# A change to a kernel

A Trainium2 kernel in raw Bass. Each change is traced through the code before it is run; then its result is given, and at the end why.

## The inputs

From the reference program:

~~~python
kernel_name = 'mk_sandwich_d1_jaxref_r2_9c4913'
~~~

The reference program's inputs, by name, type and shape:

~~~text
L0_attn_x: float32 [4, 2048, 512]
L0_attn_Wq: float32 [512, 512]
L0_attn_Wk: float32 [512, 512]
L0_attn_Wv: float32 [512, 512]
L0_attn_Wg: float32 [512, 512]
L0_attn_Wb: float32 [512, 512]
L0_attn_Wa: float32 [16, 512]
L0_attn_dt_bias: float32 [16]
L0_attn_A_log: float32 [16]
L0_attn_norm_w: float32 [32]
L0_attn_Wo: float32 [512, 512]
L0_attn_bo: float32 [512]
L0_ffn_col_emb: float32 [16, 512]
L0_ffn_gate_w1: float32 [512, 256]
L0_ffn_gate_b1: float32 [256]
L0_ffn_gate_w2: float32 [256, 16]
L0_ffn_gate_b2: float32 [16]
L0_ffn_W_cols: float32 [16, 512, 128]
L0_ffn_b_cols: float32 [16, 128]
L0_ffn_proj_w: float32 [2048, 512]
L0_ffn_proj_b: float32 [512]
L0_ffn_ln_g: float32 [512]
L0_ffn_ln_b: float32 [512]
~~~

## The kernel

This version passes the check below. Parts that the changes do not touch are left out, as marked.

~~~python
import math
from collections import Counter
from contextlib import ExitStack
import concourse.bass as bass
from concourse import mybir
F32 = mybir.dt.float32
I32 = mybir.dt.int32
U32 = mybir.dt.uint32
ALU = mybir.AluOpType
ACT = mybir.ActivationFunctionType
AX = mybir.AxisListType
B, L, D = 4, 2048, 512
H, DH = 16, 32
P = 128
KD = D // P
# ... lines 16 to 21 left out
C = DH
# ... lines 23 to 25 left out
G = KD * B
NP = 5
E, N = 16, 128
HID = 256
ROWS = B * L
XSW = D + 4
# ... lines 32 to 38 left out
NEG = -1.0e30
WID = [CS - 1 - s for s in range(CS - 1)]
GU = G // 2
NW = 3
# ... lines 43 to 45 left out
TURNS = [
    ("xT", 0), ("xT", 1), ("rms", 0), ("rms", 1), ("logits",), ("qk", 0), ("qk", 1), ("ss", 0), ("qk", 2), ("ss", 1),
    ("G", 0), ("G", 1), ("wo", 0), ("wo", 1), ("rank",), ("ss", 2), ("qk", 3), ("gate", 0), ("ss", 3), ("gate", 1),
# ... lines 49 to 52 left out
READ_BY = dict(xT="xT_ready", qk="q_sq_ready", ss="ss_read", alpha="alpha_read", rms="rms_read", G="eg_ready", wo="wo_read",
               rank="rank_read", gate="gate_read", beta="beta_read", v="v_read", xfT="xfT_ready", hid="h_ready",
               logits="logits_read")
class Chain:
    def __init__(self, eng, sem, s, sent):
        self.eng, self.sem, self.s, self.sent, self.n = eng, sem, s, sent, 0
    def __call__(self, ins, signal=None, behind=0, hold=False):
# ... lines 60 to 66 left out
        ins.then_inc(self.sem, 1)
        if behind is not None:
            self.eng.wait_ge(self.sem, self.n - behind)
    def hold(self, signal, behind=0):
        self.eng.wait_ge(self.s[signal], self.sent[signal] - behind)
def sandwich_kernel(nc, x, w_in, wa, dt_bias, a_log, norm_w, wo, bo, col_emb, gw1, gb1, gw2, gb2,
                    w_cols, b_cols, proj_w, proj_b, ln_g, ln_b,
                    c_sq, c_sel, c_mask, c_iota, c_pad, c_tok, c_row, c_col, out, xs_dram):
    with ExitStack() as ctx:
# ... lines 76 to 79 left out
        def sem(name):
            return ctx.enter_context(nc.semaphore(name))
        squares = sb("squares", [P, 5, P])
        ident, blk1, ucum, ustrict, ones = (squares[:, i, :] for i in range(5))
        mask = sb("mask", [P, C])
        iota = sb("iota", [P, E])
        w_sb = sb("w_sb", [P, KD, NP * D])
        wa_sb = sb("wa_sb", [P, KD, H])
# ... lines 88 to 90 left out
        pb_sb = sb("pb_sb", [P, D])
        minus_pbT = sb("minus_pbT", [P, KD])
        wo_sb = sb("wo_sb", [P, KD, D])
        bo_sb = sb("bo_sb", [P, D])
        gw1_sb = sb("gw1_sb", [P, KD, HID])
        gb1_sb = sb("gb1_sb", [P, HID // P])
        gw2_sb = sb("gw2_sb", [P, HID // P, E])
        gb2_sb = sb("gb2_sb", [P, E])
        ceT = sb("ceT", [P, KD, E])
# ... lines 100 to 107 left out
        xt = sb("xt", [P, TB, D])
        xn = sb("xn", [P, TB, D])
        xT = sb("xT", [P, KD, BT])
# ... lines 111 to 135 left out
        S = sb("S", [P, G, DH])
# ... lines 137 to 140 left out
        y = sb("y", [P, TB, D])
        x1 = sb("x1", [P, TB, D])
        xfw = sb("xfw", [P, TB, XSW])
        xfT = sb("xfT", [P, KD, BT])
# ... lines 145 to 154 left out
        tok0 = sb("tok0", [P, TB])
# ... lines 156 to 160 left out
        ce = qsq[0][0:E, :]
# ... lines 162 to 164 left out
        w_flat = w_sb[:].rearrange("p k n -> p (k n)")
        def side_by_side(flat, at, n, width):
            return [flat[:, at + i * width:at + (i + 1) * width] for i in range(n)]
        def halves(*tiles):
            return [a[:].rearrange("p b d -> p (b d)")[:, n * D:(n + 1) * D] for a in tiles for n in range(2)]
        wc = w_flat[:, 0:E * D].rearrange("p (e k n) -> p e k n", e=E, k=KD)
        wcur = [a.rearrange("p (k n) -> p k n", k=KD) for a in side_by_side(xfT[:].rearrange("p k t -> p (k t)"), 0, 2, D)]
        lg_sb, lb_sb = side_by_side(w_flat, E * D, 2, D)
        pad = w_flat[:, (E + 2) * D:(E + 2) * D + XSW]
        pw = pairs_flat.rearrange("p (e d) -> p e d", e=E)
        xs = side_by_side(wo_sb[:].rearrange("p k n -> p (k n)"), 0, 3, XSW) + [
            a[:].rearrange("p g t -> p (g t)")[:, 0:XSW] for a in (silu[1], oT, ctxT)] + [
            kqd[1][:].rearrange("p g a t -> p (g a t)")[:, 0:XSW], y[:].rearrange("p b d -> p (b d)")[:, 0:XSW]]
        ya = [a[:, n * D:(n + 1) * D] for a in (eg_flat, dec_flat, beta_flat, vT_flat) for n in range(2)]
        z = halves(xt, xn) + [a[:].rearrange(f, k=4)[:, n * D:(n + 1) * D]
                              for a, f in ((xT, "p k t -> p (k t)"), (silu[0], "p (k b) t -> p (k b t)")) for n in range(2)]
        xsT = [a.rearrange("p (k t) -> p k t", k=KD) for a in side_by_side(kq_flat, 0, 2, D)]
        hm = side_by_side(kq_flat, 2 * D, 2, P)
        tb2, tb3 = (a.rearrange("p (e m) -> p e m", e=E) for a in (kq_flat, wo_sb[:].rearrange("p k n -> p (k n)")))
        krow = sb("krow", [P, P])
        col = sb("col", [P, 5, E])
# ... lines 186 to 193 left out
        tb = in_qr(3, E)
        tab = in_qr(2, P, dt=I32)
        cnt = in_qr(E, dt=I32)
        toki = in_qr(MQ, dt=I32)
        bct = in_qr(NM)
        mst = in_qr(2, 6)
        ymv = in_qr(MQ, 2)
        yr = in_qr(MQ)
        zmv = in_qr(MQ, 2)
        zr = in_qr(MQ)
        znm = in_qr(MQ)
        work = [ps(f"work{i}", [P, 512]) for i in range(NW)]
        kkq = ps("kkq", [P, G, 2, C])
        u = ps("u", [P, G, 2, C])
        uk, uq = u[:, :, 0, :], u[:, :, 1, :]
        su = ps("su", [P, G, DH])
        kkq_flat = kkq[:].rearrange("p g a t -> p (g a t)")
# ... lines 211 to 219 stand in the diff
            v_full beta_full gate_full v_read beta_read beta_ready vb_free gate_read gate_ready gate_used
            pr_ready Ak_ready kkq_full A_ready kt_ready kd_ready kqd_ready
            uk_full uq_free corr_full delT_ready S_ready su_full Sd_ready o_full
            o_sq_ready rms_full rms_read o_r_ready ctx_raw ctx_ready wo_full wo_read zn_ready
            xf_ready xfT_full xfT_ready c_ready hid_full h_ready logits_full logits_read lg_ready sig_ready d_ready e_ready
            oh_ready rank_full rank_read slot_ready scat_done
            rows_out0 rows_out1 pairs_free0 pairs_free1 pairs_in000 pairs_in001 pairs_in010 pairs_in011 pairs_in100 pairs_in101 pairs_in110 pairs_in111
            ce_sq ce_n ce_T base_ready setup_v setup_a cnt_ready table_ready
            m_t m_xsT m_h m_hm m_y m_ya m_v m_r m_n m_zr m_z m_free m_pad m_w m_bias bias_ready
                        """.split()
        names += [f"m_xs{u}" for u in range(MQ)] + [f"m_add{k}" for k in range(NPR)]
        s = {n: sem(n) for n in names}
        seen, sent = Counter(), Counter()
        def take(eng, name, n=1, free=0, use=""):
# ... lines 234 to 239 stand in the diff
            return a[:, hp * GU:(hp + 1) * GU]
        def flat(a):
            return a.rearrange("p g t -> p (g t)")
        def per_chunk(a):
            return a.rearrange("p (g c t) -> p g c t", g=GU, c=NC)
        pair_rows = nc.dram_tensor("pair_rows", (NC, 2, HP, C, G * CS + ROWGAP), F32, kind="Internal").ap()
        block = ctx.enter_context(nc.Block())
# ... lines 247 to 268 stand in the diff
                    sp.dma_start(xt[bl * T:(bl + 1) * T], x_v[bl, bass.ds(i, 1)].rearrange("i t b d -> (i t) b d"))\
                        .then_inc(s["x_loaded"], 16)
            def write_rows(c):
                take(sp, "Ak_ready")
                sp.dma_start(pair_rows[c][:, :, :, 0:G * CS].rearrange("j h s n -> (h s) j n"), Ak[c][:].rearrange("p j g t -> p j (g t)"))\
                    .then_inc(s[f"rows_out{c}"], 16)
            def fetch_pairs(c, j):
                if not j:
                    take(sp, f"rows_out{c}", 16)
                take(sp, f"pairs_free{j}", free=1)
                for n in range(2):
                    r = slice(PARTS[n], PARTS[n + 1])
                    for h in range(HP):
                        ahead = HP * n + h - OUTSTANDING
                        if ahead >= 0:
                            take(sp, f"pairs_in{j}{ahead // HP}{ahead % 2}", 16)
                        rows = pair_rows[c, j, h, j * CS + PARTS[n]:j * CS + PARTS[n + 1], 0:G * CS]
                        sp.dma_start(pairs[j][DH * h:DH * h + DH, r].rearrange("p s g t -> p s (g t)"),
                                     rows.unsqueeze(0).to_broadcast([DH, PARTS[n + 1] - PARTS[n], G * CS]))\
                            .then_inc(s[f"pairs_in{j}{n}{h % 2}"], 16)
                for odd in range(2):
                    seen[sp, f"pairs_in{j}1{odd}", ""] += 16
            def load_residual(i):
                take(sp, "xf_ready", TB, free=TB)
                take(sp, "store_done", 16 * BL, free=16 * BL)
                for bl in range(BL):
                    sp.dma_start(x1[bl * T:(bl + 1) * T], x_v[bl, bass.ds(i, 1)].rearrange("i t b d -> (i t) b d"))\
                        .then_inc(s["xres_loaded"], 16)
            def store(i):
                take(sp, "x1_ready", TB)
                for bl in range(BL):
                    sp.dma_start(out_v[bl, bass.ds(i, 1)].rearrange("i t b d -> (i t) b d"), x1[bl * T:(bl + 1) * T])\
                        .then_inc(s["store_done"], 16)
            def step(chain, after, ahead, block, following):
                if chain:
                    fetch_pairs(0, 1)
                if after:
                    load_residual(block)
                if chain:
                    write_rows(1)
                    fetch_pairs(1, 0)
                if ahead:
                    load_tokens(following)
                if chain:
                    fetch_pairs(1, 1)
                if after:
                    store(block)
                if ahead:
# ... lines 317 to 322 stand in the diff
                    for read in ("q_sq_ready", "v_read", "beta_ready", "gate_used"):
                        sp.wait_ge(s[read], (4 if read == "q_sq_ready" else 2) * NT)
                    for dst, src in ((pad, c_pad), (lg_sb, ln_g.partition_broadcast(P)), (lb_sb, ln_b.partition_broadcast(P))):
                        sp.dma_start(dst, src).then_inc(s["m_pad"], 16)
                    for e in range(0, E, 4):
                        sp.dma_start(wc[:, e:e + 4].rearrange("p e k n -> p (e k) n"),
                                     w_cols[e:e + 4].rearrange("e (k p) n -> p (e k) n", p=P)).then_inc(s["m_w"], 16)
                    for e in range(E):
                        sp.dma_start(bc[:, e:e + 1], b_cols[e:e + 1].rearrange("e n o -> (e n) o")).then_inc(s["m_bias"], 16)
                if b == NT + 1:
                    for j in range(2):
                        sp.wait_ge(s[f"pairs_free{j}"], 2 * NT)
                        e = j * (E // 2)
                        sp.dma_start(pw[:, e:e + E // 2 - 1], proj_w[e:e + E // 2 - 1].rearrange("e n d -> n e d"))\
                            .then_inc(s["m_w"], 16)
            sp.wait_ge(s["store_done"], 16 * BL * NT)
            sp.wait_ge(s["logits_read"], NT)
            for e in (E // 2 - 1, E - 1):
                sp.dma_start(pw[:, e:e + 1], proj_w[e:e + 1].rearrange("e n d -> n e d")).then_inc(s["m_w"], 16)
            sp.wait_ge(s["m_pad"], 48)
            sp.wait_ge(s["cnt_ready"], 1)
            for e in range(E):
                behind = nc.sync.value_load(cnt[0:1, e:e + 1], min_val=0, max_val=PADROW)
                sp.dma_start(xs_dram[bass.ds(behind, P)], pad).then_inc(s["m_pad"], 16)
            sp.dma_start(xs_dram[PADROW:PADROW + P], pad).then_inc(s["m_pad"], 16)
            sp.wait_ge(s["m_pad"], 48 + 16 * (E + 1))
            sp.wait_ge(s["table_ready"], 1)
            sp.wait_ge(s["scat_done"], 16 * TB * NT)
            for m in range(NM):
                r_m = nc.sync.value_load(tab[0:1, 1, m:m + 1], min_val=0, max_val=PADROW)
                take(sp, "m_free", free=MQ)
                sp.dma_start(xs[m % MQ], xs_dram[bass.ds(r_m, P)]).then_inc(s[f"m_xs{m % MQ}"], 16)
        @block.tensor
        def _(pe):
            holder, uses = {}, Counter()
            def into(*use):
                before = holder.get(BANK[use])
                if before:
                    pe.wait_ge(s[before[0]], before[1])
                uses[use[0]] += HID // P if use[0] == "hid" else 1
# ... lines 363 to 368 stand in the diff
                for f in range(KD):
                    mm = pe.matmul(w[:, half * BT:(half + 1) * BT], w_sb[:, f, j * D + hg * P:j * D + (hg + 1) * P],
                                   xT[:, f, :], start=(f == 0), stop=(f == KD - 1))
                if half:
                    mm.then_inc(s[name + "_full"], 1)
            def squares_sum(n):
                take(pe, "q_sq_ready")
                w = into("ss", n)
                pe.matmul(w, blk1, qsq[n % 2][:], start=True, stop=True).then_inc(s["ss_full"], 1)
            def turn(name, src, n):
                w = into(name, n)
                for half in range(2):
                    f = 2 * n + half
                    for tb in range(TB):
                        mm = pe.transpose(w[:, half * BT + tb * P:half * BT + (tb + 1) * P], src[:, tb, f * P:(f + 1) * P], ident)
                mm.then_inc(s[name + "_full"], 1)
            def on_tiles(product):
                for g in range(G):
# ... lines 387 to 397 left out
                take(pe, "S_ready")
                on_tiles(lambda g, q, q_half: pe.matmul(
                    u[q, g].rearrange("p a t -> p (a t)"), S[q, g, :], kqd[c][q, g].rearrange("p a t -> p (a t)"),
                    start=(g % (G // 2) == 0), stop=True, skip_group_check=True)).then_inc(s["uk_full"], 1)
            def first_half_to_u(c):
                take(pe, "A_ready")
                take(pe, "delT_ready")
                on_tiles(lambda g, q, q_half: pe.matmul(
                    uk[q, g, CS:C], delT[c][q_half, g, :], Ak[c][q_half, 1, g, :],
                    start=False, stop=True, skip_group_check=True)).then_inc(s["corr_full"], 1)
            def chunk_to_outputs(c):
                on_tiles(lambda g, q, q_half: pe.matmul(
                    uq[q, g], delT[c][q, g, :], Aq[c][q, g, :], start=False, stop=True, skip_group_check=True))\
                    .then_inc(s["o_full"], 1)
            def change_state(c):
                take(pe, "delT_ready")
                take(pe, "kd_ready")
# ... lines 415 to 420 stand in the diff
                    mm = pe.matmul(w[:, at:at + H], xT[:, f, tb * P:(tb + 1) * P], wa_sb[:, f, :],
                                   start=(f == 0), stop=(f == KD - 1))
                if tb == TB - 1:
                    mm.then_inc(s["alpha_full"], 1)
            def decays(hp):
                w = into("G", hp)
                for half in range(2):
                    hg = 2 * hp + half
                    for tb in range(TB):
                        mm = pe.matmul(w[:, half * BT + tb * P:half * BT + (tb + 1) * P],
                                       lax[:, tb, hg * HP:(hg + 1) * HP, :].rearrange("p h e -> p (h e)"), ucum,
                                       start=True, stop=True)
                mm.then_inc(s["G_full"], 1)
            def outputs_squares_sum(hp):
                take(pe, "o_sq_ready")
# ... lines 436 to 447 stand in the diff
                        mm = pe.matmul(w[:, n * BT:(n + 1) * BT], gw1_sb[:, f, n * P:(n + 1) * P], xfT[:, f, :],
                                       start=(f == 0), stop=(f == KD - 1))
                mm.then_inc(s["hid_full"], 1)
            def gate_logits(tb):
                if tb == 0:
                    take(pe, "h_ready", HID // P)
                w = bank("logits") if tb else into("logits")
                tok = slice(tb * P, (tb + 1) * P)
                for f in range(KD):
                    pe.matmul(w[:, tb * 2 * E:tb * 2 * E + E], xfT[:, f, tok], ceT[:, f, :],
                              start=(f == 0), stop=(f == KD - 1))
                for n in range(HID // P):
                    mm = pe.matmul(w[:, tb * 2 * E + E:(tb + 1) * 2 * E], hT[n][:, tok], gw2_sb[:, n, :],
                                   start=(n == 0), stop=(n == HID // P - 1))
                if tb == TB - 1:
                    mm.then_inc(s["logits_full"], 1)
            def ranks():
# ... lines 465 to 475 left out
            def step(p, chain, after, ahead, late):
# ... lines 477 to 490 left out
                if ahead:
# ... lines 492 to 494 left out
                    project("qk", 0, 0, 0)
                    project("qk", 0, 0, 1)
                if chain:
                    first_half_to_u(0)
                if ahead:
                    project("qk", 0, 1, 0)
                    project("qk", 0, 1, 1)
                    squares_sum(0)
                    project("qk", 1, 0, 0)
                    project("qk", 1, 0, 1)
# ... lines 505 to 521 left out
                if ahead:
                    squares_sum(2)
                    project("qk", 1, 1, 0)
                    project("qk", 1, 1, 1)
# ... lines 526 to 536 left out
                    key_products(0)
                if ahead:
                    project("beta", 3, 1, 0)
                    project("beta", 3, 1, 1)
                if after:
                    take(pe, "xf_ready", TB)
                    turn("xfT", xfw, 0)
                    turn("xfT", xfw, 1)
                if ahead:
                    project("v", 2, 0, 0)
                    project("v", 2, 0, 1)
                if chain:
                    change_state(1)
                if after:
                    take(pe, "xfT_ready", 2)
                    gate_hidden()
                if chain:
                    chunk_to_outputs(1)
# ... lines 555 to 561 stand in the diff
                mm = pe.transpose(work[0][:, k * E:(k + 1) * E], ce[:, k * P:(k + 1) * P], ident[0:E, 0:E])
            for k in range(KD):
                mm = pe.transpose(work[0][:, KD * E + k:KD * E + k + 1], pb_sb[0:1, k * P:(k + 1) * P], ident[0:1, 0:1])
            mm.then_inc(s["ce_T"], 1)
            for b in range(NT + 3):
                step((b + 1) % 2, 1 <= b <= NT, 2 <= b <= NT + 1, b < NT, b >= 3)
            def turn_rows(m):
                u = m % MQ
                take(pe, f"m_xs{u}", 16)
                take(pe, "m_xsT", free=2, use="bank")
                for f in range(KD):
                    mm = pe.transpose(m_tp[m % 2][:, f * P:(f + 1) * P], xs[u][:, f * P:(f + 1) * P], ident)
                mm.then_inc(s["m_t"], 1)
            def neurons(m):
                take(pe, "m_xsT")
                take(pe, "m_hm", free=2, use="bank")
                for f in range(KD):
                    mm = pe.matmul(m_hp[m % 2], wcur[m % 2][:, f, :], xsT[m % 2][:, f, :],
                                   start=(f == 0), stop=(f == KD - 1))
                mm.then_inc(s["m_h"], 1)
            def columns_result(m, e):
                take(pe, "m_hm")
                take(pe, "m_ya", free=2)
                pe.matmul(m_yp[m % 2], hm[m % 2], pw[:, bass.ds(e, 1), :].rearrange("p e d -> p (e d)"), start=True, stop=True)\
                    .then_inc(s["m_y"], 1)
            pe.wait_ge(s["m_w"], 16 * (E // 4 + 4))
            pe.wait_ge(s["table_ready"], 1)
# ... lines 589 to 597 left out
        def _(act):
# ... lines 599 to 603 left out
            def norm_tokens(dst, src, rn, ready):
                for tb in range(TB):
                    link(nc.scalar.activation(dst[:, tb, 0:D], src[:, tb, :], ACT.Identity,
                                              scale=rn[:, 0, tb:tb + 1], bias=rn[:, 1, tb:tb + 1]), ready)
            def by_column(dst, src, scale, behind=1):
                for tb in range(TB):
                    link(nc.scalar.activation(dst[:, tb:tb + 1], src[:, tb:tb + 1], ACT.Identity, scale=scale[:, tb:tb + 1]),
# ... lines 611 to 624 left out
            def length_of_normed(mv, rn):
# ... lines 626 to 628 left out
                link(nc.scalar.activation(n2, n2, ACT.Relu, scale=float(D), bias=minus_tiny[:]))
# ... lines 630 to 637 left out
            def copy_turned(name, dst, n):
                take(act, name + "_full")
                link(nc.scalar.activation(dst[:, 2 * n:2 * n + 2, :].rearrange("p k t -> p (k t)"), bank(name, n), ACT.Copy), name + "_ready")
            def copy_and_square(n):
                j, hp = divmod(n, 2)
                take(act, "qk_full")
                nc.scalar.activation(unit(kq, hp)[:, :, :, 1 - j, :], per_chunk(bank("qk", n)), ACT.Copy)
                link(nc.scalar.activation(qsq[n % 2][:], bank("qk", n), ACT.Square), "q_sq_ready")
# ... lines 646 to 680 left out
            def step(p, chain, after, ahead, late):
# ... lines 682 to 743 left out
                    beta_sigmoid(1)
                if after:
                    copy_turned("xfT", xfT, 0)
                    copy_turned("xfT", xfT, 1)
                if ahead:
                    copy_values(0)
                if after:
                    take(act, "hid_full")
                    for n in range(HID // P):
                        link(nc.scalar.activation(hT[n], bank("hid")[:, n * BT:(n + 1) * BT], ACT.Gelu, bias=gb1_sb[:, n:n + 1]), "h_ready")
                load_ln_exp()
                if chain:
                    copy_outputs(1)
                if ahead:
                    take(act, "gate_used", 2)
                if chain:
                    square_outputs(0)
# ... lines 761 to 767 stand in the diff
            link(nc.scalar.activation(neg_a[:], neg_a[:], ACT.Exp))
            act.sem_inc(s["setup_a"], 1)
            link(nc.scalar.activation(junk[0:E, 0, :], ce, ACT.Square, accum_out=ce_s[:, 0:1]))
            act.sem_inc(s["ce_sq"], 1)
            take(act, "x_mv_ready")
            token_norm(x_rn, x_mv)
            norm_tokens(xn, xt, x_rn, "xn_ready")
            for b in range(NT + 3):
                step((b + 1) % 2, 1 <= b <= NT, 2 <= b <= NT + 1, b < NT, b >= 3)
            nc.scalar.preload_act_table_set("gelu_and_others")
            def column_weights(m, e):
                take(act, "m_h", free=2, use="weights")
                nc.scalar.activation(wcur[m % 2], wc[:, bass.ds(e, 1)].rearrange("p e k n -> p (e k) n"), ACT.Copy)
            def copy_turned_rows(m):
                take(act, "m_t")
                for f in range(KD):
                    ins = nc.scalar.activation(xsT[m % 2][:, f, :], m_tp[m % 2][:, f * P:(f + 1) * P], ACT.Identity,
                                               bias=minus_pbT[:, f:f + 1])
# ... lines 786 to 809 left out
        def _(pool):
            link = Chain(pool, pool_step, s, sent)
            def decay_state(p, c):
                take(pool, "S_ready")
                nc.gpsimd.tensor_tensor(Sd[:], S[:], eg_end[p][:, :, c:c + 1].to_broadcast([P, G, DH]), ALU.mult)\
                    .then_inc(s["Sd_ready"], 1)
            def decay_k_and_q(c):
                link(nc.gpsimd.tensor_tensor(kqd[c][:], kq[:, :, c], eg[:, :, c * C:(c + 1) * C].unsqueeze(2).to_broadcast([P, G, 2, C]),
                                             ALU.mult), "kqd_ready")
            def pairs_times_beta(c, j, parts=(0, 1)):
                for n in parts:
                    take(pool, f"pairs_in{j}{n}0", PAIRS_IN // 2)
                    take(pool, f"pairs_in{j}{n}1", PAIRS_IN // 2)
                    for t0 in range(PARTS[n], PARTS[n + 1]):
                        a = pairs[j][:, t0, :, t0 + 1:CS]
                        t = c * C + j * CS + t0 + 1
                        ins = nc.gpsimd.tensor_tensor(a, a, beta[:, :, t:t + WID[t0]], ALU.mult)
                    ins.then_inc(s["pr_ready"], 1)
            def step(p, chain, after, ahead, late, added):
                if chain:
# ... lines 830 to 832 left out
                    for c in range(NC):
                        take(pool, "kt_ready")
                        link(nc.gpsimd.tensor_tensor(kd[c][:], kd[c][:], dec[:, :, c * C + C - 1:c * C + C].to_broadcast([P, G, C]),
                                                     ALU.mult), "kd_ready")
# ... lines 837 to 839 left out
                if after:
                    for hp in range(2):
                        take(pool, "ctx_raw")
                        nc.gpsimd.tensor_tensor(unit(ctxT, hp), unit(ctxT, hp), unit(silu[1 - p], hp), ALU.mult)\
# ... lines 844 to 846 left out
                if ahead:
                    for hp in range(2):
# ... lines 849 to 852 left out
                        link(nc.gpsimd.tensor_tensor(by_chunk, by_chunk, mask[:].unsqueeze(1).to_broadcast([P, GU * NC, C]), ALU.add),
                             "diff_ready")
                if late:
                    take(pool, "slot_ready")
                    link(nc.gpsimd.tensor_tensor(xfw[:, :, 0:D], xfw[:, :, 0:D], pb_sb[:].unsqueeze(1).to_broadcast([P, TB, D]), ALU.add))
                    for tb in range(TB):
                        nc.gpsimd.indirect_dma_start(
                            xs_dram, bass.IndirectOffsetOnAxis(ap=slot[:, tb:tb + 1].bitcast(U32), axis=0),
                            xfw[:, tb, :], None).then_inc(s["scat_done"], 16)
                if chain:
                    decay_state(p, 1)
                    pairs_times_beta(1, 1, (0,))
                if late:
                    pool.wait_ge(s["scat_done"], added)
                if after:
                    take(pool, "xres_loaded", 16 * BL)
                    for tb in range(TB):
                        take(pool, "zn_ready")
                        link(nc.gpsimd.tensor_tensor(x1[:, tb, :], x1[:, tb, :], y[:, tb, :], ALU.add), "x1_ready")
                if chain:
                    pairs_times_beta(1, 1, (1,))
                if ahead:
                    take(pool, "eg_ready", 2)
                    take(pool, "kq_ready", 4)
# ... lines 877 to 883 stand in the diff
            pool.sem_inc(s["base_ready"], 1)
            for b in range(NT + 3):
                step((b + 1) % 2, 1 <= b <= NT, 2 <= b <= NT + 1, b < NT, b >= 3, 16 * TB * (b - 2))
            def inverse_std(r, mv, k, signal=None, round=0):
                two = slice(2 * k, 2 * k + 2)
                link(nc.gpsimd.tensor_scalar(r[:, two], mv[:, two, 1], 1e-5, None, ALU.add))
                if round:
                    pool.wait_ge(s[f"m_add{k}"], 32 * round)
                link(nc.gpsimd.tensor_tensor(r[:, two], r[:, two], minus_half[:].to_broadcast([P, 2]), ALU.pow), signal)
            def first_std(n):
                k = n % NPR
                take(pool, "m_v")
                inverse_std(yr, ymv, k, "m_r", n // NPR)
                for u in (2 * k, 2 * k + 1):
                    link(nc.gpsimd.tensor_copy(toki[:, u:u + 1], xs[u][:, D + 1:D + 2]), "m_free")
            def second_std(n):
                k = n % NPR
                take(pool, "m_n")
                inverse_std(zr, zmv, k)
                for u in (2 * k, 2 * k + 1):
                    link(nc.gpsimd.tensor_scalar(znm[:, u:u + 1], zmv[:, u, 0:1], zr[:, u:u + 1], -1.0, ALU.mult, ALU.mult),
# ... lines 905 to 924 left out
        def _(dve):
# ... lines 926 to 930 left out
            def rsqrt(r, var, t):
                link(v.tensor_scalar(r.bitcast(I32), var.bitcast(I32), -0.5, RSQRT_GUESS, ALU.mult, ALU.add))
                for _ in range(3):
                    link(v.tensor_tensor(t, r, r, ALU.mult))
                    link(v.scalar_tensor_tensor(t, t, -0.5, var, ALU.mult, ALU.mult))
                    link(v.scalar_tensor_tensor(r, t, 1.5, r, ALU.add, ALU.mult))
            def token_stats(src, mv, tb, ready):
                link(v.bn_stats(stats[:, tb, :], src[:, tb, :]))
                link(v.bn_aggr(mv[:, tb, :], stats[:, tb, :]), ready if tb == TB - 1 else None)
            def next_tokens_stats():
                take(dve, "x_loaded", 16 * BL)
                for tb in range(TB):
                    token_stats(xt, x_mv, tb, "x_mv_ready")
            def decay_products(c):
                take(dve, "kkq_full")
                d = dec[:, :, c * C:(c + 1) * C]
                link(v.tensor_tensor(Ak[c][:].rearrange("p j g t -> p g j t"),
                                     kkq[:, :, 0, :].rearrange("p g (j t) -> p g j t", j=2),
                                     d.rearrange("p g (j t) -> p g j t", j=2), ALU.mult), "Ak_ready")
                link(v.tensor_tensor(Aq[c][:], kkq[:, :, 1, :], d, ALU.mult), "A_ready")
            def solve_half(c, j, between={}):
# ... lines 952 to 955 left out
                for i, g in enumerate(turns):
                    link(v.tensor_tensor(uk[:, g, h], uk[:, g, h], beta[:, g, th], ALU.mult),
                         "vb_free" if i and (c, j) == (NC - 1, 1) else None, behind=1, hold=True)
                for t0 in range(CS - 1):
# ... lines 960 to 965 left out
                    for i, g in enumerate(turns):
                        link(v.tensor_tensor(Ut[:, g, 0:n], pr[:, g], uk[:, g, at:at + 1].to_broadcast([P, G // 2, n]), ALU.mult),
# ... lines 968 to 976 left out
            def scale(n):
                j, hp = divmod(n, 2)
                take(dve, "q_r_ready")
                link(v.tensor_tensor(unit(kq, hp)[:, :, :, 1 - j, :], unit(kq, hp)[:, :, :, 1 - j, :], per_chunk(qr[n][:]), ALU.mult), "kq_ready")
# ... lines 981 to 985 left out
            def log_alpha():
                take(dve, "la_l_ready")
                link(v.scalar_tensor_tensor(alog[:, 1, :], alog[:, 0, :], 0.0, alog[:, 3, :], ALU.max, ALU.add))
                link(v.tensor_tensor(la[:], alog[:, 1, :].rearrange("p (b h) -> p b h", b=TB),
                                     neg_a[:].unsqueeze(1).to_broadcast([P, TB, H]), ALU.mult), "la_ready")
            def normed_outputs(hp):
                take(dve, "o_r_ready")
                link(v.scalar_tensor_tensor(flat(unit(ctxT, hp)), flat(unit(oT, hp)), nw[:], qr[2 + hp][:], ALU.mult, ALU.mult), "ctx_raw")
            def output_rows(tb):
                take(dve, "wo_full")
                link(v.tensor_tensor(y[:, tb, :], bank("wo", tb), bo_sb[:], ALU.add), "wo_read", hold=True)
            def gate_values(p, hp):
                half_silu = flat(unit(silu[1 - p], hp))
                take(dve, "gate_ready")
                link(v.scalar_tensor_tensor(half_silu, gate_t[hp], 1.0, half_silu, ALU.add, ALU.mult), "gate_used")
            def logits_of_columns():
                take(dve, "logits_full")
                lw = bank("logits")[:, 0:2 * TB * E].rearrange("p (b a e) -> p b a e", b=TB, a=2)
                link(v.tensor_tensor(lt[:, 1], lw[:, :, 1, :], gb2_sb[:].unsqueeze(1).to_broadcast([P, TB, E]), ALU.add))
                link(v.tensor_scalar(lt[:, 1], lt[:, 1], -87.5, None, ALU.max), "lg_ready")
                link(v.tensor_tensor(lt[:, 0], lw[:, :, 0, :], c_rstd[:].unsqueeze(2).to_broadcast([P, TB, E]), ALU.mult), "logits_read")
            def choose_columns():
# ... lines 1008 to 1013 left out
                link(v.scalar_tensor_tensor(flat2(lt[:, 4]), flat2(lt[:, 2]), 0.0, flat2(from_last[:]), ALU.is_ge, ALU.mult))
                link(v.tensor_reduce(l1[:, 1, :], lt[:, 4], AX.X, ALU.max))
                link(v.tensor_tensor(oh[:], lt[:, 4], l1[:, 1, :].unsqueeze(2).to_broadcast([P, TB, E]), ALU.is_equal))
                link(v.tensor_tensor(ohs[:], oh[:], col[:, 1, :].unsqueeze(1).to_broadcast([P, TB, E]), ALU.mult), "oh_ready")
            def weigh_columns():
                take(dve, "e_ready")
                link(v.tensor_reduce(l1[:, 2, :], lt[:, 3], AX.X, ALU.add))
                link(v.reciprocal(xfw[:, :, D], l1[:, 2, :]))
                link(v.tensor_scalar(xfw[:, :, D + 1], xfw[:, :, D + 1], float(T), None, ALU.add))
            def rows_of_tokens():
# ... lines 1024 to 1028 left out
                link(v.tensor_tensor(lt[:, 5], lt[:, 5], oh[:], ALU.mult))
                link(v.tensor_reduce(slotf[:], lt[:, 5], AX.X, ALU.add))
                link(v.tensor_copy(slot[:], slotf[:]), "slot_ready")
            def step(p, chain, after, ahead, late):
# ... lines 1033 to 1068 left out
                if ahead:
                    next_tokens_stats()
# ... lines 1071 to 1077 left out
                    solve_half(1, 0)
                if ahead:
                    scale(1)
                    scale(2)
                    scale(3)
                if after:
                    for tb in range(TB):
                        take(dve, "x1_ready")
                        token_stats(x1, x1_mv, tb, "x1_mv_ready")
                if ahead:
                    take(dve, "dec_ready", 2)
                if chain:
                    take(dve, "corr_full")
                    solve_half(1, 1, {PARTS[1]: lambda: decay_products(0)} if ahead else {})
                elif ahead:
                    decay_products(0)
                if ahead:
                    gate_values(p, 0)
# ... lines 1096 to 1102 stand in the diff
            link(v.memset(lnq[:], -0.5 * math.log(DH)))
            link(v.memset(eps5[:], 1e-5))
            link(v.memset(three_halves[:], 1.5))
            link(v.memset(tiny[:], 1e-24))
            link(v.memset(minus_tiny[:], -1e-24))
            link(v.memset(xfw[:, :, D + 2:XSW], 0.0))
            dve.sem_inc(s["setup_v"], 1)
# ... lines 1110 to 1115 stand in the diff
            rsqrt(ce_s[:, 2:3], ce_s[:, 1:2], ce_s[:, 3:4])
            link(v.tensor_scalar(ce, ce, ce_s[:, 2:3], None, ALU.mult))
            dve.sem_inc(s["ce_n"], 1)
            dve.wait_ge(s["ce_T"], 1)
            dve.sem_inc(s["ce_T"], -1)
            link(v.tensor_copy(ceT[:].rearrange("p k e -> p (k e)"), work[0][:, 0:KD * E]))
            link(v.tensor_scalar(minus_pbT[:], work[0][:, KD * E:KD * E + KD], -1.0, None, ALU.mult))
            dve.wait_ge(s["base_ready"], 1)
            dve.sem_inc(s["base_ready"], -1)
            link(v.tensor_scalar(xfw[:, :, D + 1], tok0[:], -float(T), None, ALU.add))
# ... lines 1126 to 1132 stand in the diff
            link(v.tensor_tensor(cnt, tb[:, 2, :], col[:, 2, :], ALU.add))
            dve.sem_inc(s["cnt_ready"], 1)
            link(v.tensor_tensor(base[:], tb[:, 2, :], col[:, 1, :], ALU.mult))
            full = ROWS // P
            link(v.tensor_scalar(tabf[:, 0, :], krow[:], float(P), None, ALU.mult))
            link(v.tensor_tensor(tb2[:, :, 0:full], base[:].unsqueeze(2).to_broadcast([P, E, full]),
                                 tabf[:, 0, 0:full].unsqueeze(1).to_broadcast([P, E, full]), ALU.is_gt))
            link(v.tensor_reduce(tb[:, 0, :], tb2[:, :, 0:full], AX.X, ALU.add))
            link(v.tensor_copy(tb[:, 1, :], tb[:, 0, :]))
            for e in range(1, E):
                link(v.tensor_tensor(tb[:, 1, e:e + 1], tb[:, 1, e:e + 1], tb[:, 1, e - 1:e], ALU.add))
            link(v.tensor_tensor(tb2[:, :, 0:NM], tb[:, 1, :].unsqueeze(2).to_broadcast([P, E, NM]),
                                 krow[:, 0:NM].unsqueeze(1).to_broadcast([P, E, NM]), ALU.is_le))
            link(v.tensor_reduce(tabf[:, 1, 0:NM], tb2[:, :, 0:NM].rearrange("p e m -> p m e"), AX.X, ALU.add))
            for n, step in ((2, tb[:, 0, :]), (3, col[:, 3, :]), (4, col[:, 4, :])):
                link(v.tensor_tensor(tb3[:, :, 0:NM], tb2[:, :, 0:NM], step.unsqueeze(2).to_broadcast([P, E, NM]), ALU.mult))
                link(v.tensor_reduce(tabf[:, n, 0:NM], tb3[:, :, 0:NM].rearrange("p e m -> p m e"), AX.X, ALU.add))
            link(v.tensor_tensor(tabf[:, 2, 0:NM], krow[:, 0:NM], tabf[:, 2, 0:NM], ALU.subtract))
            link(v.tensor_scalar(tabf[:, 4, 0:NM], tabf[:, 4, 0:NM], 1.0, float(P), ALU.add, ALU.mult))
            link(v.tensor_tensor(tabf[:, 4, 0:NM], tabf[:, 4, 0:NM], tabf[:, 2, 0:NM], ALU.mult))
            link(v.tensor_tensor(tab[:, 1, 0:NM], tabf[:, 3, 0:NM], tabf[:, 4, 0:NM], ALU.add))
            link(v.tensor_scalar(tab[:, 0, 0:NM], tabf[:, 1, 0:NM], float(E - 1), None, ALU.min))
            dve.sem_inc(s["table_ready"], 1)
            dve.wait_ge(s["m_bias"], 16 * E)
            link(v.tensor_tensor(tb2[:, :, 0:NM], tabf[:, 1, 0:NM].unsqueeze(1).to_broadcast([P, E, NM]),
                                 iota[:].unsqueeze(2).to_broadcast([P, E, NM]), ALU.is_equal))
            link(v.tensor_tensor(tb2[:, :, 0:NM], tb2[:, :, 0:NM], bc[:].unsqueeze(2).to_broadcast([P, E, NM]), ALU.mult))
# ... lines 1160 to 1167 left out
            def add_to_rows(n):
                pair = (2 * n % MQ, 2 * n % MQ + 1)
                for i, u in enumerate(pair):
                    take(dve, "m_y")
                    take(dve, "m_z", free=MQ)
                    link(v.scalar_tensor_tensor(ya[u], m_yp[i], xs[u][:, D:D + 1], xs[u][:, 0:D], ALU.mult, ALU.add), "m_ya")
                row_stats(ymv, pair, "m_v", "m_ya")
            def norm_rows(n):
                pair = (2 * n % MQ, 2 * n % MQ + 1)
                take(dve, "m_r")
                for u in pair:
                    link(v.scalar_tensor_tensor(ya[u], ya[u], ymv[:, u, 0:1], lg_sb, ALU.subtract, ALU.mult), behind=1)
                for u in pair:
                    link(v.scalar_tensor_tensor(ya[u], ya[u], yr[:, u:u + 1], lb_sb, ALU.mult, ALU.add), behind=1)
# ... lines 1182 to 1195 left out
def constants():
# ... lines 1197 to 1199 left out
    squares = np.stack([np.eye(P), same, same & (p[:, None] <= p[None, :]), p[:, None] < p[None, :],
                        np.ones((P, P))], axis=1)
    sel = same[:, None, :] & ((p % DH)[:, None] == np.arange(C)[None, :])[:, :, None]
    mask = np.where(np.arange(C)[None, :] >= (p % DH)[:, None], 0.0, NEG)
    iota = np.broadcast_to(np.arange(E), (P, E))
    pad = np.zeros((P, XSW))
    pad[:, D + 1] = 2 * ROWS
    tok = (np.arange(TB)[None, :] * BL + p[:, None] // T) * L + p[:, None] % T
    row = np.broadcast_to(p, (P, P))
    col = np.broadcast_to(column_rows(), (P, 5, E))
    return {n: np.ascontiguousarray(a, dtype=np.float32) for n, a in
            dict(c_sq=squares, c_sel=sel, c_mask=mask, c_iota=iota, c_pad=pad, c_tok=tok, c_row=row, c_col=col).items()}
def kernel(**inputs):
# ... lines 1213 to 1215 left out
    a = {n[3:]: np.asarray(v) for n, v in inputs.items()}
    laid = {
        "x": a["attn_x"],
        "w_in": np.concatenate([a[f"attn_W{n}"].T for n in "qkvbg"], axis=1),
        "wa": a["attn_Wa"].T, "dt_bias": a["attn_dt_bias"], "a_log": a["attn_A_log"], "norm_w": a["attn_norm_w"],
        "wo": a["attn_Wo"].T, "bo": a["attn_bo"], "col_emb": a["ffn_col_emb"],
        "gw1": a["ffn_gate_w1"], "gb1": a["ffn_gate_b1"].reshape(HID // P, P).T, "gw2": a["ffn_gate_w2"], "gb2": a["ffn_gate_b2"],
        "w_cols": a["ffn_W_cols"], "b_cols": a["ffn_b_cols"][:, :, None], "proj_w": a["ffn_proj_w"].reshape(E, N, D),
        "proj_b": a["ffn_proj_b"], "ln_g": a["ffn_ln_g"], "ln_b": a["ffn_ln_b"], **constants(),
# ... lines 1225 to 1227 left out
    for name, v in laid.items():
        arrays[f"in_{name}"] = v = np.ascontiguousarray(v)
        args[name] = nc.dram_tensor(f"in_{name}", v.shape, mybir.dt.from_np(v.dtype), kind="ExternalInput").ap()
    out = nc.dram_tensor("out", (B, L, D), F32, kind="ExternalOutput").ap()
# ... lines 1232 to 1234 left out
~~~

## The check

Each version is built for the chip and then run in the instruction-level simulator with its race detector on. The run must end, and the outputs must be finite and agree with the reference within bounds. A version can fail by a data race, a semaphore race, a deadlock, NaN or inf, wrong values, a read of memory that it has not written, or a refusal by the build. The simulator fills memory that was never written with NaN and refuses most reads of bytes that still belong to an earlier tile. The race detector takes semaphore waits and drains, with what follows from them, as order. Queue order serves between TensorE's matmuls and transposes, except in the row-tile case below; on another engine it does not order a compute instruction's write after an earlier compute instruction's read, whatever the distance. It also counts as data races, when nothing orders them, two engines on one PSUM bank and 32-partition quadrant, reads included; two matmuls from different row tiles of one tiling mode into one bank and quadrant; and two Pool instructions in which different Q7 cores both read or both write the same 16 partitions, the cores being counted from each operand's start partition. A wait on an engine's compute instruction covers its earlier compute instructions. Most reads of SBUF or PSUM bytes last written under another tensor's name are refused, padding included.

## Change 1, to the kernel above

~~~diff
--- before.py
+++ after.py
@@ -211,9 +211,8 @@
         m_tp = [w[:] for w in work[0:2]]
         m_hp = [u[:].rearrange("p g a t -> p (g a t)")[:, n * D:n * D + P] for n in range(2)]
         m_yp = [kkq_flat[:, n * D:(n + 1) * D] for n in range(2)]
-        loaded = sem("loaded")
         dve_step, act_step, pool_step = sem("dve_step"), sem("act_step"), sem("pool_step")
-        names = """x_loaded xres_loaded x1_ready store_done
+        names = """loaded qk_loaded gates_loaded out_loaded x_loaded xres_loaded x1_ready store_done
             x_mv_ready y_mv_ready x1_mv_ready xn_ready xT_full xT_ready alpha_full alpha_read la_l_ready la_ready lax_ready
             G_full g_copied gT_ready diff_ready dec_ready eg_ready
             qk_full q_sq_ready ss_full ss_read q_r_ready kq_ready
@@ -234,6 +233,10 @@
             seen[eng, name, use] += n
             if seen[eng, name, use] > free:
                 eng.wait_ge(s[name], seen[eng, name, use] - free)
+        def have(eng, part):
+            if not seen[eng, part, ""]:
+                seen[eng, part, ""] = 16 * len(loads[part])
+                eng.wait_ge(s[part], 16 * len(loads[part]))
         def bank(*use):
             return work[BANK[use]][:]
         def unit(a, hp):
@@ -247,22 +250,22 @@
         x_v = x.rearrange("(bh bl) (i t) d -> bl i t bh d", bl=BL, t=T)
         out_v = out.rearrange("(bh bl) (i t) d -> bl i t bh d", bl=BL, t=T)
         out_rows = out.rearrange("b l d -> (b l) d")
-        loads = [
-            (squares[:], c_sq), (mask[:], c_mask), (iota[:], c_iota), (tok0[:], c_tok), (krow[:], c_row), (col[:], c_col),
-            (w_sb[:], w_in.rearrange("(k p) n -> p k n", p=P)),
-            (wa_sb[:], wa.rearrange("(k p) n -> p k n", p=P)),
+        w_k = w_in.rearrange("(k p) n -> p k n", p=P)
+        small_loads = [
+            (squares[:], c_sq), (ce, col_emb), (pb_sb[:], proj_b.partition_broadcast(P)),
+            (mask[:], c_mask), (iota[:], c_iota), (tok0[:], c_tok), (krow[:], c_row), (col[:], c_col),
             (dtb[:], dt_bias.partition_broadcast(P)), (neg_a[:], a_log.partition_broadcast(P)),
-            (wo_sb[:], wo.rearrange("(k p) n -> p k n", p=P)), (bo_sb[:], bo.partition_broadcast(P)),
-            (gw1_sb[:], gw1.rearrange("(k p) n -> p k n", p=P)),
-            (gb1_sb[:], gb1), (pb_sb[:], proj_b.partition_broadcast(P)),
-            (gw2_sb[:], gw2.rearrange("(k p) n -> p k n", p=P)), (gb2_sb[:], gb2.partition_broadcast(P)),
-            (ce, col_emb),
+            (bo_sb[:], bo.partition_broadcast(P)), (gb1_sb[:], gb1), (gb2_sb[:], gb2.partition_broadcast(P)),
         ] + [(nw[DH * h:DH * h + DH, :], norm_w.rearrange("(p o) -> p o", o=1)) for h in range(HP)]
-        ALL = 16 * len(loads)
+        qk_loads = [(w_sb[:, :, 0:D], w_k[:, :, 0:D]), (wa_sb[:], wa.rearrange("(k p) n -> p k n", p=P)),
+                    (w_sb[:, :, D:2 * D], w_k[:, :, D:2 * D])]
+        gate_loads = [(w_sb[:, :, j * D:(j + 1) * D], w_k[:, :, j * D:(j + 1) * D]) for j in (4, 3, 2)]
+        out_loads = [(wo_sb[:], wo.rearrange("(k p) n -> p k n", p=P)), (gw1_sb[:], gw1.rearrange("(k p) n -> p k n", p=P)),
+                     (gw2_sb[:], gw2.rearrange("(k p) n -> p k n", p=P))]
+        loads = dict(loaded=small_loads, qk_loaded=qk_loads, gates_loaded=gate_loads, out_loaded=out_loads)
+        ALL = 16 * len(small_loads)
         @block.sync
         def _(sp):
-            for dst, src in loads:
-                sp.dma_start(dst, src).then_inc(loaded, 16)
             def load_tokens(i):
                 take(sp, "eg_ready", 2, free=2)
                 for bl in range(BL):
@@ -317,6 +320,9 @@
                     write_rows(0)
                     fetch_pairs(0, 0)
             load_tokens(0)
+            for part, copies in loads.items():
+                for dst, src in copies:
+                    sp.dma_start(dst, src).then_inc(s[part], 16)
             for b in range(NT + 3):
                 step(1 <= b <= NT, 2 <= b <= NT + 1, b < NT, b - 2, min(b + 1, NT - 1))
                 if b == NT:
@@ -363,6 +369,7 @@
                 holder[BANK[use]] = READ_BY[use[0]], uses[use[0]]
                 return bank(*use)
             def project(name, j, hp, half):
+                have(pe, "qk_loaded" if name == "qk" else "gates_loaded")
                 use = (name, hp if name != "qk" else 2 * j + hp)
                 w = bank(*use) if half else into(*use)
                 hg = 2 * hp + half
@@ -415,6 +422,7 @@
                 on_tiles(lambda g, q, q_half: pe.matmul(
                     su[q, g, :], kd[c][q, g, :], delT[c][q, g, :], start=True, stop=True)).then_inc(s["su_full"], 1)
             def log_alpha(tb, late):
+                have(pe, "qk_loaded")
                 w = bank("alpha") if tb or late else into("alpha")
                 at = 2 * TB * E + tb * H
                 for f in range(KD):
@@ -436,12 +444,14 @@
                 w = into("rms", hp)
                 pe.matmul(w, blk1, osq[hp], start=True, stop=True).then_inc(s["rms_full"], 1)
             def output_projection(tb):
+                have(pe, "out_loaded")
                 w = into("wo", tb)
                 for hg in range(KD):
                     mm = pe.matmul(w, flat(ctxT[:, hg * B + tb * BL:hg * B + (tb + 1) * BL, :]), wo_sb[:, hg, :],
                                    start=(hg == 0), stop=(hg == KD - 1))
                 mm.then_inc(s["wo_full"], 1)
             def gate_hidden():
+                have(pe, "out_loaded")
                 w = into("hid")
                 for n in range(HID // P):
                     for f in range(KD):
@@ -555,7 +565,7 @@
                 if ahead:
                     project("v", 2, 1, 0)
                     project("v", 2, 1, 1)
-            pe.wait_ge(loaded, ALL)
+            pe.wait_ge(s["loaded"], ALL)
             pe.wait_ge(s["ce_n"], 1)
             pe.sem_inc(s["ce_n"], -1)
             for k in range(KD):
@@ -761,7 +771,7 @@
                     square_outputs(1)
                 if ahead:
                     copy_values(1)
-            act.wait_ge(loaded, ALL)
+            act.wait_ge(s["loaded"], ALL)
             load_ln_exp()
             act.wait_ge(s["setup_v"], 1)
             act.sem_inc(s["setup_v"], -1)
@@ -877,7 +887,7 @@
                     decay_k_and_q(0)
                     take(pool, "beta_ready", 2)
                     pairs_times_beta(0, 0)
-            pool.wait_ge(loaded, ALL)
+            pool.wait_ge(s["loaded"], ALL)
             link(nc.gpsimd.memset(minus_half[:], -0.5))
             link(nc.gpsimd.memset(S[:], 0.0), "S_ready")
             link(nc.gpsimd.memset(base[:], 0.0))
@@ -1096,7 +1106,7 @@
                     gate_values(p, 1)
                 if chain:
                     add_to_state()
-            dve.wait_ge(loaded, ALL)
+            dve.wait_ge(s["loaded"], ALL)
             link(v.memset(eps6[:], 1e-6))
             link(v.memset(half[:], 0.5))
             link(v.tensor_scalar(nw[:], nw[:], 0.5, None, ALU.mult))
@@ -1110,6 +1120,7 @@
             dve.wait_ge(s["setup_a"], 1)
             dve.sem_inc(s["setup_a"], -1)
             link(v.tensor_scalar(neg_a[:], neg_a[:], -1.0, None, ALU.mult))
+            next_tokens_stats()
             dve.wait_ge(s["ce_sq"], 1)
             dve.sem_inc(s["ce_sq"], -1)
             link(v.tensor_scalar(ce_s[:, 1:2], ce_s[:, 0:1], 1e-24, None, ALU.max))
@@ -1126,7 +1137,6 @@
             link(v.tensor_copy(rows[:], col[:, 0, :]))
             for n in range(TB):
                 link(v.tensor_scalar(from_last[:, n, :], iota[:], -1.0, float(E), ALU.mult, ALU.add))
-            next_tokens_stats()
             for b in range(NT + 3):
                 step((b + 1) % 2, 1 <= b <= NT, 2 <= b <= NT + 1, b < NT, b >= 3)
             link(v.tensor_tensor(tb[:, 2, :], rows[:], col[:, 0, :], ALU.subtract))
~~~

### Trace

1. The diff, hunk by hunk.
- Names: the lone semaphore `loaded` goes; `loaded qk_loaded gates_loaded out_loaded` join `names`.
- `have(eng, part)`: new, waits once per engine and part for the full count.
- `loads`: split into small, qk, gate and out lists; `w_sb` now arrives as five column blocks.
- SP: `load_tokens(0)` precedes the weight copies.
- PE: `have` in `project`, `log_alpha`, `output_projection` and `gate_hidden`.
- PE, ACT, Pool and DVE prologues: `wait_ge(s["loaded"], ALL)`, where ALL covers only the small copies.
- DVE: `next_tokens_stats()` moves from the end of setup to just before the `ce_sq` wait. It touches `xt`, `stats`, `x_mv`, `x_loaded`, `x_mv_ready` and, downstream, `xn` and the work banks.

2. Counts. There are 13 entries in `small_loads` plus HP = P // DH = 4 slices of `nw`: the printed ones are squares, ce, pb, mask, iota, tok0, krow, col, dtb, neg_a, bo, gb1, gb2. So ALL = 16·17 = 272, and SP posts 17 copies of 16. `qk_loaded` gets 3 copies and its wait is 48; `gates_loaded` 3 and 48; `out_loaded` 3 and 48. Does a shared semaphore let one copy stand in for another? The Trainium skill's DMA page warns that partial counts prove nothing while several DMAs share a semaphore. Every wait here asks for the total that will ever be posted, so only all copies together meet it.

3. Are all five `w_sb` blocks loaded before their reads? Projections read `w_sb[:, f, j*D + hg*P ...]`. For "qk", j is 0 or 1, columns 0 to 1023, both in `qk_loads`. For j = 2, 3, 4 the columns run 1024 to 2559 and `gate_loads` carries (4, 3, 2). `have` is called before the matmul for both halves; the first call waits and later ones find `seen` at 48. `wa_sb` is read in `log_alpha` after `have(pe, "qk_loaded")`. `wo_sb` and `gw1_sb` follow `have(pe, "out_loaded")`, and `gw2_sb` is read in `gate_logits`, which needs `h_ready`, which follows `hid_full` from `gate_hidden`. Loaded bytes precede every printed read.

4. Can the tail overwrite `w_sb` or `wo_sb` while an initial copy is still in flight? SP's `wc`, `pad` and `lg_sb` copies wait on `q_sq_ready` 4·NT, `v_read`, `beta_ready` and `gate_used` 2·NT. Those follow PE projections, which followed the 48-count waits. DVE writes `tb3` over `wo_sb` after `wo_full` in `output_rows`, and PE had waited on `out_loaded` before. Ordered through PE.

5. `load_tokens(0)`: `take(sp, "eg_ready", 2, free=2)` gives seen 2, not above 2, so no wait. The token DMAs fill `xt`, and DVE takes `x_loaded` 16·BL. Does the new DVE position hang? DVE needs `x_loaded`, which needs only SP; ACT increments `setup_a`, squares `ce`, increments `ce_sq`, then takes `x_mv_ready`. DVE posts `x_mv_ready` before waiting on `ce_sq`. No cycle.

6. What did the old position of `next_tokens_stats()` hold back? Old DVE order: wait `ce_n` work, `wait_ge(s["ce_T"], 1)`, `tensor_copy(ceT..., work[0][:, 0:KD * E])`, `tensor_scalar(minus_pbT, work[0][:, KD*E:KD*E+KD] ...)`, then the `base_ready` wait, `rows`, `from_last`, then the statistics. `x_mv_ready` therefore came after both reads of `work[0]`. ACT's `norm_tokens(xn, xt, x_rn, "xn_ready")` waits on `x_mv_ready`, and PE's turning of tokens needs `xn`. That chain ordered PE's reuse of the work banks behind DVE's reads.

7. New order, with values. DVE: stats, `x_mv_ready`; wait `ce_sq`; normalise `ce`; `ce_n` = 1. ACT meanwhile computes `x_rn` and `xn`, raising `xn_ready`, with nothing further from DVE. PE: waits `ce_n`, issues KD = 4 transposes into `work[0]` columns 0 to 63 (E = 16) and 4 into columns 64 to 67, the last raising `ce_T`. PE then enters step b = 0, where only `ahead` holds.

8. Does `into` guard the bank? `before = holder.get(BANK[use])` starts from `holder, uses = {}, Counter()`. The setup transposes write `work[0]` directly and enter no holder. So the first `into` of each bank finds None and emits no wait. `turn("xT", 0)` would fill 512 columns by transposes, columns 0 to 67 included. PE does not wait for anything after `ce_T`; the only DVE progress it has seen is `ce_n`, which precedes DVE's reads.

9. Is `("xT", 0)` on bank 0? The lines defining `BANK` are left out. The answer does not lean on that one entry: there are NW = 3 banks, and whichever turn first falls on bank 0 has no holder. The first turns of step 0 are `xT` 0 and 1, and their read signal is posted by ACT (`xT_ready`). It does not show DVE past its copy of `work[0]`. Lines 477 to 490, with the start of PE's `ahead` part, and lines 492 to 494 are also left out; the old program needed nothing there beyond the xn chain.

10. Could DVE's reads be ordered by anything else? After `ce_T` DVE posts only its own step count and, later, signals from its first step; no printed PE or ACT line waits on it before PE's first bank use. Queue order on PE covers its own writes, not DVE's reads. The PSUM page of the Trainium skill says engine accesses to one bank and 32-partition quadrant must be semaphore-guarded, and that a TensorE write meeting a VectorE read raises a collision and returns wrong data. Here a PE write to `work[0]` and two DVE reads of `work[0]` share the bank with no order.

11. Remaining: `ce` lies in `qsq[0]`. ACT writes it after `qk_full`, which PE posts after its transposes of `ce`, so that stays ordered. `ceT` and `minus_pbT` are read by PE and ACT much later, behind DVE signals. `xfw` memsets precede `setup_v`. `x_mv` and `stats` are private to the token chain at that point. Three added semaphores are a small growth.

12. Weighing: weight splitting closes everywhere printed. Moving the statistics removed the only dependence between DVE's reads of `work[0]` and PE's first reuse of that bank. The missing order is a property of the program, met in the prologue before any wrong value could reach an output. A data race on PSUM bank `work[0]` is the forecast; the residual doubt is the unseen BANK and the left-out PE lines.

Verdict before the run: it fails with a data race (chance of passing: 8 in 100).

### Result

The version failed with a data race.

~~~text
PsumBankConflict: PSUM bank conflict (core 0): PE WRITE(work0) and the earlier DVE READ(work0) both use PSUM bank 0, partitions 0-31, and nothing orders them: the earlier instruction is DVE instruction #28 and engine PE is only synchronized with DVE instructions through #26.
Prior Instruction I-47054 : DVE TensorScalarPtr wait:S[dve_step]>=26 out=[dt.float32@minus_pbT_set:[[4, 128], [1, 4]]] in=[dt.float32@work0_set+64:[[512, 128], [1, 4]], -1] op0=AluOpType.mult reverse0=False op1=AluOpType.bypass reverse1=False apply_transpose=False is_tensor_scalar_addr=False is_scalar_tensor_tensor=False is_tensor_tensor_scan=False negate_second_output=False  update:S[dve_step]++1
Current Instruction I-3979 :  PE Matmult wait:S[xn_ready]>=2 out=[dt.float32@work0_set:[[512, 128], [1, 128]]] in=[dt.float32@squares_set:[[640, 128], [1, 128]], dt.float32@xn_set:[[1024, 128], [1, 128]]] start_tensor_calc=True stop_tensor_calc=True is_transpose=True tile_size=(128, 128) tile_position=(0, 0) 
~~~

## Trying a fix

Step 8 already found it. DVE instruction #28 is the `minus_pbT` read of `work[0]`; PE, synchronized through #26, knows only `ce_n`. Its Matmult waits on `xn_ready` at 2. PE needs a signal posted after both reads; waiting once before the step loop keeps the statistics early.

~~~diff
--- before.py
+++ after.py
@@ -224,5 +224,5 @@
             oh_ready rank_full rank_read slot_ready scat_done
             rows_out0 rows_out1 pairs_free0 pairs_free1 pairs_in000 pairs_in001 pairs_in010 pairs_in011 pairs_in100 pairs_in101 pairs_in110 pairs_in111
-            ce_sq ce_n ce_T base_ready setup_v setup_a cnt_ready table_ready
+            ce_sq ce_n ce_T ce_read base_ready setup_v setup_a cnt_ready table_ready
             m_t m_xsT m_h m_hm m_y m_ya m_v m_r m_n m_zr m_z m_free m_pad m_w m_bias bias_ready
                         """.split()
@@ -574,4 +574,5 @@
                 mm = pe.transpose(work[0][:, KD * E + k:KD * E + k + 1], pb_sb[0:1, k * P:(k + 1) * P], ident[0:1, 0:1])
             mm.then_inc(s["ce_T"], 1)
+            pe.wait_ge(s["ce_read"], 1)
             for b in range(NT + 3):
                 step((b + 1) % 2, 1 <= b <= NT, 2 <= b <= NT + 1, b < NT, b >= 3)
@@ -1132,4 +1133,5 @@
             link(v.tensor_copy(ceT[:].rearrange("p k e -> p (k e)"), work[0][:, 0:KD * E]))
             link(v.tensor_scalar(minus_pbT[:], work[0][:, KD * E:KD * E + KD], -1.0, None, ALU.mult))
+            dve.sem_inc(s["ce_read"], 1)
             dve.wait_ge(s["base_ready"], 1)
             dve.sem_inc(s["base_ready"], -1)
~~~

`link` makes DVE wait for its own read before `ce_read` rises, and PE waits for 1 before any step, so both `work[0]` reads precede every reuse. DVE needs only `ce_T` from PE by then, so no cycle forms. The cost is one more semaphore. The remaining risk is a later fault from the split loads or the moved statistics that this one hid behind left-out lines. Chance of passing: 88 in 100.

The patched version passed the check.

The run confirms that the race is gone and that no second fault showed in the check; the patched version was not run on a chip. This is a cure: the write now follows both reads. "knows only `ce_n`" is too narrow, since `xn_ready` also carries `x_mv_ready`; `ce_n` is merely the latest signal. That `link` waits by default on DVE rests on a left-out definition. It gives up overlapping these reads with PE's first step. An entry in `holder` that names `ce_read` and 1 for the bank could replace the separate wait, though not the signal; that form was not run.

## Why change 1 failed

The deciding rule, stated by the check, is that two engines using one PSUM bank and quadrant need a synchronized order. Before the change, the statistics followed the reads on DVE, and the chain through `x_mv_ready` and `xn_ready` protected them incidentally.

The Trainium skill's PSUM page says a TensorE write meeting a VectorE read there raises a collision and gives wrong data. Even without overlap, the write could replace the columns before DVE reads them, so a chip is exposed to harm.

The trace in hindsight. The forecast before the first run was right, by the real cause. Steps 6 to 8 decided it and step 10 confirmed it.

Step 8 has one false phrase, "PE does not wait for anything after `ce_T`": the reported PE instruction waits for `xn_ready`. On DVE that wait covers nothing after the statistics, so the conclusion stands.

Step 9 had to leave `BANK` and lines 477 to 490 and 492 to 494 unread; the message settles it, with the token transpose writing `work0_set`. Step 2 took HP = P // DH from left-out lines; 13 + 4 = 17 copies and 272 hold under it. Step 11's order for later reads of `ceT` and `minus_pbT` was asserted without quoted lines. The patched version keeps the split loads and the early statistics, and the check found no fault in them.

To carry over. When a producer is moved earlier on its engine, list the reads and writes it used to follow and check whether its signal was their only order against another engine's reuse of the same memory. Look first at setup uses that bypass the bank bookkeeping.
